# A change to a kernel

A Trainium2 kernel in Tile. Each change is traced through the code before it is run; then its result is given, and at the end why.

## The kernel

This version passes the check below.

~~~python
from contextlib import ExitStack
import concourse.bass as bass
import concourse.tile as tile
from concourse import mybir
from concourse.masks import make_identity
from concourse._compat import with_exitstack
F32 = mybir.dt.float32
AF = mybir.ActivationFunctionType
ALU = mybir.AluOpType
AX = mybir.AxisListType
PSUM = bass.MemoryType.PSUM
EPS = 1e-5
MAX_REL = 16
MASKED = -1e30
ORDER = (7, 1, 6, 0, 5, 3, 4, 2)
@with_exitstack
def tile_attn_ffn_block(
    ctx: ExitStack,
    tc: tile.TileContext,
    x: bass.AP,
    Wq: bass.AP,
    Wk: bass.AP,
    Wv: bass.AP,
    Wp: bass.AP,
    bp: bass.AP,
    rel_table: bass.AP,
    W_r: bass.AP,
    W_k: bass.AP,
    W_v: bass.AP,
    mu_r: bass.AP,
    mu_k: bass.AP,
    out: bass.AP,
):
    nc = tc.nc
    B, T, C = x.shape
    H, _, D = Wq.shape
    P = 128
    NT = T // P
    NC = C // P
    NPAIR = H // 2
    NCP = NT // 2
    CT = 2 * P
    HB = 512
    BW = P + MAX_REL
    WL = P - 1 + BW
    QD = 32
    NQ = P // QD
    QSCALE = D**-0.5
    assert (NT, NC) == (8, 2)
    const = ctx.enter_context(tc.tile_pool(name="const", bufs=1))
    ctx.enter_context(tc.manual_schedule())
    ident = const.tile([P, P], F32, name="ident")
    make_identity(nc, ident)
    wp_sb = const.tile([P, NPAIR, C], F32, name="wp_sb")
    wrT = const.tile([P, NC, C], F32, name="wrT")
    wkT = const.tile([P, NC, C], F32, name="wkT")
    wvT = const.tile([P, NC, C], F32, name="wvT")
    bp_bc = const.tile([P, C], F32, name="bp_bc")
    mu = const.tile([P, 2, NC], F32, name="mu")
    onem = const.tile([P, 2, NC], F32, name="onem")
    bm = const.tile([P, H, BW], F32, name="bm")
    mhalf = const.tile([P, 2], F32, name="mhalf")
    nc.gpsimd.memset(mhalf, -0.5)
    dram = ctx.enter_context(tc.tile_pool(name="dram", bufs=1, space=bass.MemoryType.DRAM))
    ps_l = ctx.enter_context(tc.tile_pool(name="ps_l", bufs=1, space=PSUM))
    ps_h = ctx.enter_context(tc.tile_pool(name="ps_h", bufs=1, space=PSUM))
    ps_m = ctx.enter_context(tc.tile_pool(name="ps_m", bufs=2, space=PSUM))
    small = ctx.enter_context(tc.tile_pool(name="small", bufs=4))
    ins = ctx.enter_context(tc.tile_pool(name="ins", bufs=2))
    acts = ctx.enter_context(tc.tile_pool(name="acts", bufs=2))
    def pm_tile(name):
        return ps_m.tile([P, HB], F32, tag="pm", name=name)
    def load_rows(b, c, what):
        t = ins.tile(
            [P, 2, C], F32, tag=what, name=f"{what}_{b}_{c}", bufs=2 if what == "xin" else 1
        )
        nc.sync.dma_start(
            t, x[b, c * CT : (c + 1) * CT, :].rearrange("(n p) c -> p n c", p=P)
        )
        return t
    def load_weights(pr):
        res = []
        for name, w in (("wq", Wq), ("wk", Wk)):
            t = ins.tile([P, NC, P], F32, tag=name, name=f"{name}_{pr}")
            for cc in range(NC):
                nc.sync.dma_start(
                    t[:, cc, :].rearrange("p (h d) -> p h d", d=D),
                    w[2 * pr : 2 * pr + 2, cc * P : (cc + 1) * P, :].rearrange("h p d -> p h d"),
                )
            res.append(t)
        t = ins.tile([P, 2, NC, D], F32, tag="wv", name=f"wv_{pr}")
        nc.sync.dma_start(
            t.rearrange("p h c d -> p (h c) d"),
            Wv[2 * pr : 2 * pr + 2].rearrange("h (c p) d -> p (h c) d", p=P),
        )
        res.append(t)
        return res
    def norm_stats(src, what):
        st = small.tile([P, 2, 6], F32, tag="st", name=f"st_{what}")
        mv = small.tile([P, 2, 2], F32, tag="mv", name=f"mv_{what}")
        for i in range(2):
            nc.vector.bn_stats(st[:, i, :], src[:, i, :])
            nc.vector.bn_aggr(mv[:, i, :], st[:, i, :])
        ve = small.tile([P, 2], F32, tag="ve", name=f"ve_{what}")
        nc.vector.tensor_scalar(ve, mv[:, :, 1], EPS, None, ALU.add)
        rs = small.tile([P, 2], F32, tag="rs", name=f"rs_{what}")
        nc.gpsimd.tensor_tensor(rs, ve, mhalf, ALU.pow)
        nb = small.tile([P, 2], F32, tag="nb", name=f"nb_{what}")
        nc.vector.scalar_tensor_tensor(nb, mv[:, :, 0], -1.0, rs, ALU.mult, ALU.mult)
        return rs, nb
    def normed(dst, src, rn):
        rs, nb = rn
        for i in range(2):
            nc.gpsimd.tensor_scalar(
                dst[:, i, :], src[:, i, :], rs[:, i : i + 1], nb[:, i : i + 1], ALU.mult, ALU.add
            )
    def turned(dst, src, what):
        pm = pm_tile(f"pm_t_{what}")
        pmv = pm.rearrange("p (c t) -> p c t", c=NC)
        for k in range(2):
            for cc in range(NC):
                nc.tensor.transpose(
                    pmv[:, cc, k * P : (k + 1) * P], src[:, k, cc * P : (cc + 1) * P], ident
                )
        nc.scalar.copy(dst, pmv)
    first_rows = [load_rows(0, c, "xin") for c in range(2)]
    first_w = load_weights(0)
    with tc.tile_pool(name="prep", bufs=1) as prep:
        tab = prep.tile([P, MAX_REL + 1, H], F32, name="tab")
        nc.scalar.dma_start(
            tab.rearrange("p k h -> p (k h)"),
            rel_table[0 : MAX_REL + 1, :].rearrange("k h -> (k h)").partition_broadcast(P),
        )
        raws = []
        for src in (W_r, W_k, W_v):
            raw = prep.tile([P, NC, C], F32, tag="raw", name="raw", bufs=3)
            nc.scalar.dma_start(raw, src.rearrange("(k p) c -> p k c", p=P))
            raws.append(raw)
        nc.scalar.dma_start(bp_bc, bp.partition_broadcast(P))
        for i, m in enumerate((mu_r, mu_k)):
            nc.scalar.dma_start(mu[:, i, :], m.rearrange("(k p) -> p k", p=P))
        line = prep.tile([P, H, WL], F32, name="line")
        nc.gpsimd.memset(line[:, :, 0:P], 0.0)
        nc.gpsimd.memset(line[:, :, P + MAX_REL : WL], MASKED)
        nc.vector.tensor_tensor(
            line[:, :, P : P + MAX_REL],
            tab[:, 1 : MAX_REL + 1, :].rearrange("p k h -> p h k"),
            tab[:, 0:1, :].rearrange("p k h -> p h k").to_broadcast([P, H, MAX_REL]),
            ALU.subtract,
        )
        skew = dram.tile([P, H * WL], F32, name="skew")
        nc.sync.dma_start(skew, line.rearrange("p h w -> p (h w)"))
        moved = bass.AP(
            tensor=skew.tensor,
            offset=skew.offset + P - 1,
            ap=[[H * WL - 1, P], [WL, H], [1, BW]],
        )
        nc.sync.dma_start(bm, moved)
        nc.vector.tensor_scalar(onem, mu, -1.0, 1.0, ALU.mult, ALU.add)
        for raw, dst, scale in zip(raws, (wrT, wkT, wvT), (1.0, 1.0, 0.5)):
            pm = pm_tile("pm_w")
            pmv = pm.rearrange("p (c t) -> p c t", c=NC)
            for cc in range(NC):
                for dd in range(NC):
                    nc.tensor.transpose(
                        pmv[:, cc, dd * P : (dd + 1) * P], raw[:, dd, cc * P : (cc + 1) * P], ident
                    )
            nc.scalar.mul(dst, pmv, scale)
    nc.sync.dma_start(wp_sb, Wp.rearrange("(k p) c -> p k c", p=P))
    turnp = ctx.enter_context(tc.tile_pool(name="turnp", bufs=1))
    turn_l = turnp.tile([P, NT, NQ, 2, 2, QD], F32, name="turn_l")
    nc.vector.memset(turn_l[:, NT - 1, :, 0, :, :], 0.0)
    def stages_in(b, halves):
        for c in range(NCP):
            box = {}
            def s0(c=c, box=box):
                box["x"] = first_rows[c] if b == 0 and c < 2 else load_rows(b, c, "xin")
            def s1(c=c, box=box):
                box["rn"] = norm_stats(box["x"], f"in_{b}_{c}")
            def s2(c=c, box=box):
                xn = acts.tile([P, 2, C], F32, tag="xn", name=f"xn_in_{b}_{c}")
                normed(xn, box["x"], box["rn"])
                box["xn"] = xn
            def s3(c=c, box=box):
                if c % 2 == 0:
                    halves.append(
                        acts.tile([P, NC, HB], F32, tag=f"xnT{c // 2}", name=f"xnT_{b}_{c // 2}")
                    )
                o = (c % 2) * CT
                turned(halves[c // 2][:, :, o : o + CT], box["xn"], f"in_{b}_{c}")
            yield from (s0, s1, s2, s3)
    def stages_out(b, c, oT, ys):
        box = {}
        def s0():
            box["x"] = load_rows(b, c, "xre")
            box["ao"] = acts.tile([P, 2, C], F32, tag="ao", name=f"ao_{b}_{c}")
        def mm(k):
            def go():
                pm = pm_tile(f"pm_p_{b}_{c}_{k}")
                for pr in range(NPAIR):
                    nc.tensor.matmul(
                        pm[:, :C],
                        oT[pr, c][:, k * P : (k + 1) * P],
                        wp_sb[:, pr, :],
                        start=(pr == 0),
                        stop=(pr == NPAIR - 1),
                    )
                nc.vector.tensor_tensor(box["ao"][:, k, :], pm[:, :C], bp_bc, ALU.add)
            return go
        def s3():
            box["rn"] = norm_stats(box["ao"], f"ao_{b}_{c}")
        def s4():
            y = acts.tile([P, 2, C], F32, tag=f"y{c}", name=f"y_{b}_{c}", bufs=1)
            normed(y, box["ao"], box["rn"])
            nc.gpsimd.tensor_tensor(y, y, box["x"], ALU.add)
            ys[c] = y
        return [s0, mm(0), mm(1), s3, s4]
    def stages_ffn(b, c, ys, carry):
        box = {}
        def s0():
            box["rn"] = norm_stats(ys[c], f"y_{b}_{c}")
        def s1():
            box["yn"] = acts.tile([P, 2, C], F32, tag="xn", name=f"yn_{b}_{c}")
            normed(box["yn"], ys[c], box["rn"])
        def s2():
            ynT = acts.tile([P, NC, CT + 1], F32, tag="ynT", name=f"ynT_{b}_{c}", bufs=1)
            if c == 0:
                nc.gpsimd.memset(ynT[:, :, 0], 0.0)
            else:
                nc.gpsimd.tensor_copy(ynT[:, :, 0], carry[0])
            turned(ynT[:, :, 1 : CT + 1], box["yn"], f"y_{b}_{c}")
            if c + 1 < NCP:
                carry[:] = [small.tile([P, NC], F32, tag="carry", name=f"carry_{b}_{c}")]
                nc.gpsimd.tensor_copy(carry[0], ynT[:, :, CT])
            box["ynT"] = ynT
        def mix(w, name):
            def go():
                ynT = box["ynT"]
                t = acts.tile([P, NC, CT], F32, tag=name, name=f"{name}_{b}_{c}", bufs=1)
                for cc in range(NC):
                    nc.scalar.mul(t[:, cc, :], ynT[:, cc, 0:CT], onem[:, w, cc : cc + 1])
                    nc.vector.scalar_tensor_tensor(
                        t[:, cc, :],
                        ynT[:, cc, 1 : CT + 1],
                        mu[:, w, cc : cc + 1],
                        t[:, cc, :],
                        ALU.mult,
                        ALU.add,
                    )
                box[name] = t
            return go
        def keys():
            pm = pm_tile(f"pm_k_{b}_{c}")
            pmv = pm.rearrange("p (k f) -> p k f", k=2)
            for dd in range(NC):
                for cc in range(NC):
                    nc.tensor.matmul(
                        pmv[:, dd, :],
                        wkT[:, cc, dd * P : (dd + 1) * P],
                        box["xk"][:, cc, :],
                        start=(cc == 0),
                        stop=(cc == NC - 1),
                    )
            ka = acts.tile([P, NC, CT], F32, tag="ka", name=f"ka_{b}_{c}", bufs=1)
            nc.scalar.activation(ka, pmv, AF.Relu)
            nc.gpsimd.tensor_tensor(ka, ka, ka, ALU.mult)
            box["ka"] = ka
        def second(lhs, w, what):
            pm = pm_tile(f"pm_{what}_{b}_{c}")
            pmv = pm.rearrange("p (k f) -> p k f", k=2)
            for kk in range(2):
                for cc in range(NC):
                    nc.tensor.matmul(
                        pmv[:, kk, :],
                        lhs[:, cc, kk * P : (kk + 1) * P],
                        w[:, cc, :],
                        start=(cc == 0),
                        stop=(cc == NC - 1),
                    )
            return pmv
        def gate():
            r = acts.tile([P, 2, C], F32, tag="r", name=f"r_{b}_{c}", bufs=1)
            nc.scalar.activation(r, second(box["xr"], wrT, "r"), AF.Tanh, scale=0.5)
            box["r"] = r
        def values():
            f = acts.tile([P, 2, C], F32, tag="ao", name=f"f_{b}_{c}")
            nc.vector.scalar_tensor_tensor(
                f, box["r"], 1.0, second(box["ka"], wvT, "v"), ALU.add, ALU.mult
            )
            box["f"] = f
        def s8():
            box["rn2"] = norm_stats(box["f"], f"f_{b}_{c}")
        def s9():
            f = box["f"]
            normed(f, f, box["rn2"])
            nc.gpsimd.tensor_tensor(f, f, ys[c], ALU.add)
            nc.sync.dma_start(
                out[b, c * CT : (c + 1) * CT, :].rearrange("(n p) c -> p n c", p=P), f
            )
        return [s0, s1, s2, mix(1, "xk"), mix(0, "xr"), keys, gate, values, s8, s9]
    def project(b, pr, name, w, g, half, dst, scale):
        pm = pm_tile(f"pm_{name}_{b}_{pr}_{g}")
        for cc in range(NC):
            nc.tensor.matmul(
                pm, w[:, cc, :], half[:, cc, :], start=(cc == 0), stop=(cc == NC - 1)
            )
        nc.scalar.mul(dst[:, g * HB : (g + 1) * HB], pm, scale)
    def project_v(b, pr, w, g, half, v):
        pm = pm_tile(f"pm_v_{b}_{pr}_{g}")
        pmv = pm.rearrange("p (k f) -> p k f", f=P)
        for k in range(NT // 2):
            for cc in range(NC):
                nc.tensor.matmul(
                    pmv[:, k, :],
                    half[:, cc, k * P : (k + 1) * P],
                    w[:, :, cc, :],
                    start=(cc == 0),
                    stop=(cc == NC - 1),
                )
        nc.scalar.copy(v[:, g * NT // 2 : (g + 1) * NT // 2, :], pmv)
    def scores(st, tb):
        n = (tb + 1) * P
        pool, size, tag = (ps_l, T, "sl") if n > HB else (ps_h, HB, "sh")
        s = pool.tile([P, 2, size], F32, tag=tag, name=f"s_{st['what']}_{tb}")
        for c0 in range(0, n, HB):
            c1 = min(n, c0 + HB)
            for hh in range(2):
                rows = slice(hh * D, (hh + 1) * D)
                nc.tensor.matmul(
                    s[:, hh, c0:c1],
                    st["q"][rows, tb * P : (tb + 1) * P],
                    st["k"][rows, c0:c1],
                    start=True,
                    stop=True,
                )
        return s
    def attend(st, k, o):
        pm = pm_tile(f"pm_o_{st['what']}_{k}")
        d = st["d"][k]
        long = 2 * k + 2 > NT // 2
        for jt in range(2 * k + 2):
            for hh in range(2):
                rows = slice(hh * D, (hh + 1) * D)
                if not long:
                    t0 = 0 if jt <= 2 * k else 1
                    dst = pm[rows, t0 * P : CT].rearrange("p (t j) -> p t j", j=P)
                    src = d[:, jt, t0:2, hh, :]
                elif jt <= 2 * k:
                    dst = pm[rows, :CT].rearrange("p (g j) -> p g j", j=QD)
                    src = d[:, jt, :, :, hh, :].rearrange("p q t j -> p (q t) j")
                else:
                    dst = pm[rows, :CT].rearrange("p (q t j) -> p q t j", t=2, j=QD)[:, :, 1, :]
                    src = d[:, jt, :, 1, hh, :]
                nc.tensor.matmul(
                    dst,
                    st["v"][:, jt, rows],
                    src,
                    start=(jt == 0),
                    stop=(jt == 2 * k + 1),
                )
        if long:
            nc.scalar.copy(
                o.rearrange("p (t q j) -> p t q j", t=2, j=QD),
                pm[:, :CT].rearrange("p (q t j) -> p t q j", t=2, j=QD),
            )
        else:
            nc.scalar.copy(o, pm[:, :CT])
    units = [(b, pr) for b in range(B) for pr in range(NPAIR)]
    NU = len(units)
    xnT = {b: [] for b in range(B)}
    oT = {b: {} for b in range(B)}
    ys = {b: {} for b in range(B)}
    state = {}
    weights = {0: first_w}
    def unit(u):
        if u not in state:
            b, pr = units[u]
            state[u] = {
                "what": f"{b}_{pr}",
                "q": acts.tile([P, T], F32, tag="q", name=f"q_{b}_{pr}"),
                "k": acts.tile([P, T], F32, tag="k", name=f"k_{b}_{pr}"),
                "v": acts.tile([P, NT, P], F32, tag="v", name=f"v_{b}_{pr}"),
                "d": {},
            }
        return state[u]
    def do_qk(u, name, g):
        if u < NU:
            b, pr = units[u]
            i, scale = {"q": (0, QSCALE), "k": (1, 1.0)}[name]
            project(b, pr, name, weights[u][i], g, xnT[b][g], unit(u)[name], scale)
    def do_v(u, g):
        b, pr = units[u]
        project_v(b, pr, weights[u][2], g, xnT[b][g], unit(u)["v"])
    def do_av(u, k):
        if u >= 0:
            b, pr = units[u]
            o = acts.tile([P, CT], F32, tag=f"oT{k}", name=f"oT_{b}_{pr}_{k}", bufs=NPAIR + 1)
            attend(state[u], k, o)
            oT[b][pr, k] = o
    def soft_a(u, tb, s):
        n = (tb + 1) * P
        w = min(n, BW)
        pr = units[u][1]
        nc.vector.tensor_tensor(
            s[:, :, n - w : n], s[:, :, n - w : n], bm[:, 2 * pr : 2 * pr + 2, BW - w :], ALU.add
        )
        nmax = small.tile([P, 2], F32, tag="nmax", name=f"nmax_{u}_{tb}")
        nc.vector.tensor_reduce(nmax, s[:, :, :n], AX.X, ALU.max, negate=True)
        tot = small.tile([P, 2], F32, tag="tot", name=f"tot_{u}_{tb}")
        return {"u": u, "tb": tb, "s": s, "nmax": nmax, "tot": tot, "p": []}
    def soft_exp(z, hh):
        n = (z["tb"] + 1) * P
        size, tag = (T, "pl") if n > HB else (HB, "ph")
        p = acts.tile([P, size], F32, tag=tag, name=f"p_{z['u']}_{z['tb']}_{hh}", bufs=3)
        nc.scalar.activation(
            p[:, :n],
            z["s"][:, hh, :n],
            AF.Exp,
            bias=z["nmax"][:, hh : hh + 1],
            scale=1.0,
            accum_out=z["tot"][:, hh : hh + 1],
        )
        z["p"].append(p)
    def soft_scale(z):
        n = (z["tb"] + 1) * P
        rcp = small.tile([P, 2], F32, tag="rcp", name=f"rcp_{z['u']}_{z['tb']}")
        nc.vector.reciprocal(rcp, z["tot"])
        for hh in range(2):
            p = z["p"][hh]
            nc.gpsimd.tensor_scalar(
                p[:, :n], p[:, :n], rcp[:, hh : hh + 1], 1.0, ALU.mult, ALU.mult
            )
    def turn_long(z, hh):
        tb = z["tb"]
        n = (tb + 1) * P
        nc.vector.transpose(
            turn_l[:, : tb + 1, :, tb % 2, hh, :].rearrange("p a r j -> p (a r) j"),
            z["p"][hh][:, :n].rearrange("p (a j) -> p a j", j=QD),
        )
    def shuffle(u, k):
        nj = 2 * k + 2
        d = turnp.tile([P, NT, NQ, 2, 2, QD], F32, tag="dl", name=f"d_{u}_{k}")
        for r in range(NQ):
            for q in range(NQ):
                nc.sync.dma_start(
                    d[r * QD : (r + 1) * QD, :nj, q, :, :, :].rearrange("p a t h j -> p a (t h j)"),
                    turn_l[q * QD : (q + 1) * QD, :nj, r, :, :, :].rearrange(
                        "p a t h j -> p a (t h j)"
                    ),
                )
        state[u]["d"][k] = d
    def turn_short(z):
        tb, u = z["tb"], z["u"]
        k, m = tb // 2, tb + 1
        if tb % 2:
            state[u]["d"][k] = turnp.tile(
                [P, NT // 2, 2, 2, P], F32, tag="dh", name=f"d_{u}_{k}"
            )
        d = state[u]["d"][k]
        both = 2 * m * P <= HB
        for hh in range(2):
            if hh == 0 or not both:
                pm = pm_tile(f"pm_x_{u}_{tb}_{hh}")
                pmv = pm.rearrange("p (a j) -> p a j", j=P)
            o = hh * m if both else 0
            for j in range(m):
                nc.tensor.transpose(pmv[:, o + j, :], z["p"][hh][:, j * P : (j + 1) * P], ident)
            if not both:
                nc.scalar.copy(d[:, :m, tb % 2, hh, :], pmv[:, :m, :])
        if both:
            nc.scalar.copy(
                d[:, :m, tb % 2, :, :], pmv[:, : 2 * m, :].rearrange("p (h a) j -> p a h j", h=2)
            )
    steps = [(u, tb) for u in range(NU) for tb in ORDER]
    def run_all(stages):
        for s in stages:
            s()
    run_all(stages_in(0, xnT[0]))
    for name in "kq":
        for g in range(2):
            do_qk(0, name, g)
    out_q, ffn_q, in_q, carry = [], [], [], []
    started = [False] * B
    live = {}
    live[0] = scores(unit(0), ORDER[0])
    soft = {}
    for i in range(len(steps) + 2):
        u, it = divmod(i, NT)
        b = min(u, NU - 1) // NPAIR
        pr = u % NPAIR
        if i + 1 < len(steps):
            nu, ntb = steps[i + 1]
            live[i + 1] = scores(unit(nu), ntb)
        fill = []
        if it == 0 and u < NU:
            fill = [lambda: do_v(u, 0)]
            if u + 1 < NU:
                weights[u + 1] = load_weights(units[u + 1][1])
            if pr == 0 and b + 1 < B:
                in_q = list(stages_in(b + 1, xnT[b + 1]))
        elif it == 1 and u < NU:
            fill = [lambda: do_v(u, 1)]
        elif it == 2:
            fill = [lambda: do_av(u - 1, 2)]
        elif it == 3:
            fill = [lambda: do_av(u - 1, 1)]
        elif it == 4:
            fill = [lambda: do_qk(u + 1, "k", 0), lambda: do_qk(u + 1, "q", 1)]
        elif it == 5:
            fill = [lambda: do_qk(u + 1, "k", 1)]
        elif it == 6:
            fill = [lambda: do_av(u, 3), lambda: do_qk(u + 1, "q", 0)]
        elif it == 7:
            fill = [lambda: do_av(u, 0)]
        if fill:
            fill[0]()
        if i < len(steps):
            soft[i] = soft_a(*steps[i], live.pop(i))
            soft_exp(soft[i], 0)
        for f in fill[1:]:
            f()
        if i < len(steps):
            soft_exp(soft[i], 1)
        if 0 <= i - 1 < len(steps):
            soft_scale(soft[i - 1])
        if i - 2 >= 0:
            z = soft.pop(i - 2)
            if z["tb"] >= NT // 2:
                for hh in range(2):
                    turn_long(z, hh)
                if z["tb"] % 2 == 0:
                    shuffle(z["u"], z["tb"] // 2)
            else:
                turn_short(z)
        done = None
        if it in (6, 7) and pr == NPAIR - 1 and u < NU:
            done = (b, 3 if it == 6 else 0)
        elif it in (2, 3) and pr == 0 and u > 0 and u < NU:
            done = (b - 1, 2 if it == 2 else 1)
        if ffn_q and it != 6:
            ffn_q.pop(0)()
        if out_q:
            out_q.pop(0)()
            if 0 in ys[turn_of] and not ffn_q and not started[turn_of]:
                started[turn_of] = True
                for c in range(NCP):
                    ffn_q += stages_ffn(turn_of, c, ys[turn_of], carry)
        if done:
            turn_of = done[0]
            out_q += stages_out(*done, oT[done[0]], ys[done[0]])
        if in_q and it % 2 == 1:
            in_q.pop(0)()
        if u < NU and it == 3 and pr == NPAIR - 1:
            run_all(in_q)
            in_q = []
    run_all(out_q)
    b = B - 1
    for k in (2, 1):
        do_av(NU - 1, k)
    for k in (2, 1):
        run_all(stages_out(b, k, oT[b], ys[b]))
    for c in [] if started[b] else range(NCP):
        run_all(stages_ffn(b, c, ys[b], carry))
    run_all(ffn_q)
_INS = [
    "L0_attn_x",
    "L0_attn_Wq",
    "L0_attn_Wk",
    "L0_attn_Wv",
    "L0_attn_Wp",
    "L0_attn_bp",
    "L0_attn_rel_table",
    "L0_ffn_W_r",
    "L0_ffn_W_k",
    "L0_ffn_W_v",
    "L0_ffn_mu_r",
    "L0_ffn_mu_k",
]
_OUTS = [((8, 1024, 256), "float32")]
def kernel(**inputs):
    import numpy as _np
    import concourse.bacc as _bacc
    import concourse.tile as _tile
    from concourse import mybir as _mybir
    from concourse.bass_utils import run_bass_kernel_spmd as _run
    nc = _bacc.Bacc("TRN2", target_bir_lowering=False, num_devices=1)
    arrays, args = {}, []
    for name in _INS:
        a = _np.ascontiguousarray(inputs[name])
        arrays[f"in_{name}_dram"] = a
        args.append(nc.dram_tensor(f"in_{name}_dram", a.shape, _mybir.dt.from_np(a.dtype), kind="ExternalInput").ap())
    for i, (shape, dtype) in enumerate(_OUTS):
        dt = _mybir.dt.from_np(_np.dtype(dtype))
        args.append(nc.dram_tensor(f"out_{i}_dram", shape, dt, kind="ExternalOutput").ap())
    with _tile.TileContext(nc) as tc:
        tile_attn_ffn_block(tc, *args)
    r = _run(nc, [arrays], core_ids=[0])
    got = tuple(r.results[0][f"out_{i}_dram"] for i in range(len(_OUTS)))
    return got[0]
~~~

## The check

Each version is built for the chip and then run in the instruction-level simulator with its race detector on. The run must end, and the outputs must be finite and agree with the reference within bounds. A version can fail by a data race, a semaphore race, a deadlock, NaN or inf, wrong values, a read of memory that it has not written, or a refusal by the build. The simulator fills memory that was never written with NaN and refuses most reads of bytes that still belong to an earlier tile. Tile gives a tile its slot at its first write; tiles of one tag take their slots in the order in which the code first writes them, while other ready work may be reordered; a deadlock over slots is found when the kernel is built.

## Change 1, to the kernel above

~~~diff
--- before.py
+++ after.py
@@ -78,38 +78,42 @@
             t, x[b, c * CT : (c + 1) * CT, :].rearrange("(n p) c -> p n c", p=P)
         )
         return t
-    def load_weights(pr):
+    def load_wqk(pr):
         res = []
         for name, w in (("wq", Wq), ("wk", Wk)):
-            t = ins.tile([P, NC, P], F32, tag=name, name=f"{name}_{pr}")
+            t = ins.tile([P, NC, P], F32, tag=name, name=f"{name}_{pr}", bufs=1)
             for cc in range(NC):
                 nc.sync.dma_start(
                     t[:, cc, :].rearrange("p (h d) -> p h d", d=D),
                     w[2 * pr : 2 * pr + 2, cc * P : (cc + 1) * P, :].rearrange("h p d -> p h d"),
                 )
             res.append(t)
-        t = ins.tile([P, 2, NC, D], F32, tag="wv", name=f"wv_{pr}")
+        return res
+    def load_wv(pr):
+        t = ins.tile([P, 2, NC, D], F32, tag="wv", name=f"wv_{pr}", bufs=1)
         nc.sync.dma_start(
             t.rearrange("p h c d -> p (h c) d"),
             Wv[2 * pr : 2 * pr + 2].rearrange("h (c p) d -> p (h c) d", p=P),
         )
-        res.append(t)
-        return res
+        return [t]
     def norm_stats(src, what):
         st = small.tile([P, 2, 6], F32, tag="st", name=f"st_{what}")
         mv = small.tile([P, 2, 2], F32, tag="mv", name=f"mv_{what}")
         for i in range(2):
             nc.vector.bn_stats(st[:, i, :], src[:, i, :])
+        for i in range(2):
             nc.vector.bn_aggr(mv[:, i, :], st[:, i, :])
         ve = small.tile([P, 2], F32, tag="ve", name=f"ve_{what}")
         nc.vector.tensor_scalar(ve, mv[:, :, 1], EPS, None, ALU.add)
+        nm = small.tile([P, 2], F32, tag="nm", name=f"nm_{what}")
+        nc.vector.tensor_scalar(nm, mv[:, :, 0], -1.0, None, ALU.mult)
+        return ve, nm
+    def normed(dst, src, rn, what):
+        ve, nm = rn
         rs = small.tile([P, 2], F32, tag="rs", name=f"rs_{what}")
         nc.gpsimd.tensor_tensor(rs, ve, mhalf, ALU.pow)
         nb = small.tile([P, 2], F32, tag="nb", name=f"nb_{what}")
-        nc.vector.scalar_tensor_tensor(nb, mv[:, :, 0], -1.0, rs, ALU.mult, ALU.mult)
-        return rs, nb
-    def normed(dst, src, rn):
-        rs, nb = rn
+        nc.gpsimd.tensor_tensor(nb, nm, rs, ALU.mult)
         for i in range(2):
             nc.gpsimd.tensor_scalar(
                 dst[:, i, :], src[:, i, :], rs[:, i : i + 1], nb[:, i : i + 1], ALU.mult, ALU.add
@@ -123,105 +127,60 @@
                     pmv[:, cc, k * P : (k + 1) * P], src[:, k, cc * P : (cc + 1) * P], ident
                 )
         nc.scalar.copy(dst, pmv)
-    first_rows = [load_rows(0, c, "xin") for c in range(2)]
-    first_w = load_weights(0)
-    with tc.tile_pool(name="prep", bufs=1) as prep:
-        tab = prep.tile([P, MAX_REL + 1, H], F32, name="tab")
-        nc.scalar.dma_start(
-            tab.rearrange("p k h -> p (k h)"),
-            rel_table[0 : MAX_REL + 1, :].rearrange("k h -> (k h)").partition_broadcast(P),
-        )
-        raws = []
-        for src in (W_r, W_k, W_v):
-            raw = prep.tile([P, NC, C], F32, tag="raw", name="raw", bufs=3)
-            nc.scalar.dma_start(raw, src.rearrange("(k p) c -> p k c", p=P))
-            raws.append(raw)
-        nc.scalar.dma_start(bp_bc, bp.partition_broadcast(P))
-        for i, m in enumerate((mu_r, mu_k)):
-            nc.scalar.dma_start(mu[:, i, :], m.rearrange("(k p) -> p k", p=P))
-        line = prep.tile([P, H, WL], F32, name="line")
-        nc.gpsimd.memset(line[:, :, 0:P], 0.0)
-        nc.gpsimd.memset(line[:, :, P + MAX_REL : WL], MASKED)
-        nc.vector.tensor_tensor(
-            line[:, :, P : P + MAX_REL],
-            tab[:, 1 : MAX_REL + 1, :].rearrange("p k h -> p h k"),
-            tab[:, 0:1, :].rearrange("p k h -> p h k").to_broadcast([P, H, MAX_REL]),
-            ALU.subtract,
-        )
-        skew = dram.tile([P, H * WL], F32, name="skew")
-        nc.sync.dma_start(skew, line.rearrange("p h w -> p (h w)"))
-        moved = bass.AP(
-            tensor=skew.tensor,
-            offset=skew.offset + P - 1,
-            ap=[[H * WL - 1, P], [WL, H], [1, BW]],
-        )
-        nc.sync.dma_start(bm, moved)
-        nc.vector.tensor_scalar(onem, mu, -1.0, 1.0, ALU.mult, ALU.add)
-        for raw, dst, scale in zip(raws, (wrT, wkT, wvT), (1.0, 1.0, 0.5)):
-            pm = pm_tile("pm_w")
-            pmv = pm.rearrange("p (c t) -> p c t", c=NC)
-            for cc in range(NC):
-                for dd in range(NC):
-                    nc.tensor.transpose(
-                        pmv[:, cc, dd * P : (dd + 1) * P], raw[:, dd, cc * P : (cc + 1) * P], ident
-                    )
-            nc.scalar.mul(dst, pmv, scale)
-    nc.sync.dma_start(wp_sb, Wp.rearrange("(k p) c -> p k c", p=P))
-    turnp = ctx.enter_context(tc.tile_pool(name="turnp", bufs=1))
-    turn_l = turnp.tile([P, NT, NQ, 2, 2, QD], F32, name="turn_l")
-    nc.vector.memset(turn_l[:, NT - 1, :, 0, :, :], 0.0)
-    def stages_in(b, halves):
-        for c in range(NCP):
-            box = {}
-            def s0(c=c, box=box):
-                box["x"] = first_rows[c] if b == 0 and c < 2 else load_rows(b, c, "xin")
-            def s1(c=c, box=box):
-                box["rn"] = norm_stats(box["x"], f"in_{b}_{c}")
-            def s2(c=c, box=box):
-                xn = acts.tile([P, 2, C], F32, tag="xn", name=f"xn_in_{b}_{c}")
-                normed(xn, box["x"], box["rn"])
-                box["xn"] = xn
-            def s3(c=c, box=box):
-                if c % 2 == 0:
-                    halves.append(
-                        acts.tile([P, NC, HB], F32, tag=f"xnT{c // 2}", name=f"xnT_{b}_{c // 2}")
-                    )
-                o = (c % 2) * CT
-                turned(halves[c // 2][:, :, o : o + CT], box["xn"], f"in_{b}_{c}")
-            yield from (s0, s1, s2, s3)
+    def stages_in(b, c, halves):
+        box = {}
+        def s0():
+            box["x"] = load_rows(b, c, "xin")
+        def s1():
+            box["rn"] = norm_stats(box["x"], f"in_{b}_{c}")
+        def s2():
+            box["xn"] = acts.tile([P, 2, C], F32, tag="xn", name=f"xn_in_{b}_{c}")
+            normed(box["xn"], box["x"], box["rn"], f"in_{b}_{c}")
+        def s3():
+            if c % 2 == 0:
+                halves.append(
+                    acts.tile([P, NC, HB], F32, tag=f"xnT{c // 2}", name=f"xnT_{b}_{c // 2}")
+                )
+            o = (c % 2) * CT
+            turned(halves[c // 2][:, :, o : o + CT], box["xn"], f"in_{b}_{c}")
+        return [s0, s1, s2, s3]
     def stages_out(b, c, oT, ys):
         box = {}
+        def mm(k):
+            box["pm"] = pm_tile(f"pm_p_{b}_{c}_{k}")
+            for pr in range(NPAIR):
+                nc.tensor.matmul(
+                    box["pm"][:, :C],
+                    oT[pr, c][:, k * P : (k + 1) * P],
+                    wp_sb[:, pr, :],
+                    start=(pr == 0),
+                    stop=(pr == NPAIR - 1),
+                )
+        def bias(k):
+            nc.vector.tensor_tensor(box["ao"][:, k, :], box["pm"][:, :C], bp_bc, ALU.add)
         def s0():
             box["x"] = load_rows(b, c, "xre")
             box["ao"] = acts.tile([P, 2, C], F32, tag="ao", name=f"ao_{b}_{c}")
-        def mm(k):
-            def go():
-                pm = pm_tile(f"pm_p_{b}_{c}_{k}")
-                for pr in range(NPAIR):
-                    nc.tensor.matmul(
-                        pm[:, :C],
-                        oT[pr, c][:, k * P : (k + 1) * P],
-                        wp_sb[:, pr, :],
-                        start=(pr == 0),
-                        stop=(pr == NPAIR - 1),
-                    )
-                nc.vector.tensor_tensor(box["ao"][:, k, :], pm[:, :C], bp_bc, ALU.add)
-            return go
+            mm(0)
+        def s1():
+            bias(0)
+            mm(1)
+        def s2():
+            bias(1)
+            box["rn"] = norm_stats(box["ao"], f"ao_{b}_{c}")
         def s3():
-            box["rn"] = norm_stats(box["ao"], f"ao_{b}_{c}")
-        def s4():
             y = acts.tile([P, 2, C], F32, tag=f"y{c}", name=f"y_{b}_{c}", bufs=1)
-            normed(y, box["ao"], box["rn"])
+            normed(y, box["ao"], box["rn"], f"ao_{b}_{c}")
             nc.gpsimd.tensor_tensor(y, y, box["x"], ALU.add)
             ys[c] = y
-        return [s0, mm(0), mm(1), s3, s4]
+        return [s0, s1, s2, s3]
     def stages_ffn(b, c, ys, carry):
         box = {}
         def s0():
             box["rn"] = norm_stats(ys[c], f"y_{b}_{c}")
         def s1():
             box["yn"] = acts.tile([P, 2, C], F32, tag="xn", name=f"yn_{b}_{c}")
-            normed(box["yn"], ys[c], box["rn"])
+            normed(box["yn"], ys[c], box["rn"], f"y_{b}_{c}")
         def s2():
             ynT = acts.tile([P, NC, CT + 1], F32, tag="ynT", name=f"ynT_{b}_{c}", bufs=1)
             if c == 0:
@@ -229,27 +188,29 @@
             else:
                 nc.gpsimd.tensor_copy(ynT[:, :, 0], carry[0])
             turned(ynT[:, :, 1 : CT + 1], box["yn"], f"y_{b}_{c}")
+            box["ynT"] = ynT
+        def s3():
+            ynT = box["ynT"]
             if c + 1 < NCP:
                 carry[:] = [small.tile([P, NC], F32, tag="carry", name=f"carry_{b}_{c}")]
                 nc.gpsimd.tensor_copy(carry[0], ynT[:, :, CT])
-            box["ynT"] = ynT
-        def mix(w, name):
-            def go():
-                ynT = box["ynT"]
+            for w, name in ((1, "xk"), (0, "xr")):
                 t = acts.tile([P, NC, CT], F32, tag=name, name=f"{name}_{b}_{c}", bufs=1)
                 for cc in range(NC):
                     nc.scalar.mul(t[:, cc, :], ynT[:, cc, 0:CT], onem[:, w, cc : cc + 1])
+                box[name] = t
+        def s4():
+            for w, name in ((1, "xk"), (0, "xr")):
+                for cc in range(NC):
                     nc.vector.scalar_tensor_tensor(
-                        t[:, cc, :],
-                        ynT[:, cc, 1 : CT + 1],
+                        box[name][:, cc, :],
+                        box["ynT"][:, cc, 1 : CT + 1],
                         mu[:, w, cc : cc + 1],
-                        t[:, cc, :],
+                        box[name][:, cc, :],
                         ALU.mult,
                         ALU.add,
                     )
-                box[name] = t
-            return go
-        def keys():
+        def s5():
             pm = pm_tile(f"pm_k_{b}_{c}")
             pmv = pm.rearrange("p (k f) -> p k f", k=2)
             for dd in range(NC):
@@ -261,10 +222,8 @@
                         start=(cc == 0),
                         stop=(cc == NC - 1),
                     )
-            ka = acts.tile([P, NC, CT], F32, tag="ka", name=f"ka_{b}_{c}", bufs=1)
-            nc.scalar.activation(ka, pmv, AF.Relu)
-            nc.gpsimd.tensor_tensor(ka, ka, ka, ALU.mult)
-            box["ka"] = ka
+            box["ka"] = acts.tile([P, NC, CT], F32, tag="ka", name=f"ka_{b}_{c}", bufs=1)
+            nc.scalar.activation(box["ka"], pmv, AF.Relu)
         def second(lhs, w, what):
             pm = pm_tile(f"pm_{what}_{b}_{c}")
             pmv = pm.rearrange("p (k f) -> p k f", k=2)
@@ -278,26 +237,26 @@
                         stop=(cc == NC - 1),
                     )
             return pmv
-        def gate():
-            r = acts.tile([P, 2, C], F32, tag="r", name=f"r_{b}_{c}", bufs=1)
-            nc.scalar.activation(r, second(box["xr"], wrT, "r"), AF.Tanh, scale=0.5)
-            box["r"] = r
-        def values():
+        def s6():
+            nc.gpsimd.tensor_tensor(box["ka"], box["ka"], box["ka"], ALU.mult)
+            box["r"] = acts.tile([P, 2, C], F32, tag="xk", name=f"r_{b}_{c}", bufs=1)
+            nc.scalar.activation(box["r"], second(box["xr"], wrT, "r"), AF.Tanh, scale=0.5)
+        def s7():
+            box["pv"] = second(box["ka"], wvT, "v")
+        def s8():
             f = acts.tile([P, 2, C], F32, tag="ao", name=f"f_{b}_{c}")
-            nc.vector.scalar_tensor_tensor(
-                f, box["r"], 1.0, second(box["ka"], wvT, "v"), ALU.add, ALU.mult
-            )
+            nc.vector.scalar_tensor_tensor(f, box["r"], 1.0, box["pv"], ALU.add, ALU.mult)
             box["f"] = f
-        def s8():
-            box["rn2"] = norm_stats(box["f"], f"f_{b}_{c}")
+            box["rn2"] = norm_stats(f, f"f_{b}_{c}")
         def s9():
             f = box["f"]
-            normed(f, f, box["rn2"])
+            normed(f, f, box["rn2"], f"f_{b}_{c}")
             nc.gpsimd.tensor_tensor(f, f, ys[c], ALU.add)
+        def s10():
             nc.sync.dma_start(
-                out[b, c * CT : (c + 1) * CT, :].rearrange("(n p) c -> p n c", p=P), f
+                out[b, c * CT : (c + 1) * CT, :].rearrange("(n p) c -> p n c", p=P), box["f"]
             )
-        return [s0, s1, s2, mix(1, "xk"), mix(0, "xr"), keys, gate, values, s8, s9]
+        return [s0, s1, s2, s3, s4, s5, s6, s7, s8, s9, s10]
     def project(b, pr, name, w, g, half, dst, scale):
         pm = pm_tile(f"pm_{name}_{b}_{pr}_{g}")
         for cc in range(NC):
@@ -371,7 +330,7 @@
     oT = {b: {} for b in range(B)}
     ys = {b: {} for b in range(B)}
     state = {}
-    weights = {0: first_w}
+    weights = {}
     def unit(u):
         if u not in state:
             b, pr = units[u]
@@ -394,10 +353,11 @@
     def do_av(u, k):
         if u >= 0:
             b, pr = units[u]
-            o = acts.tile([P, CT], F32, tag=f"oT{k}", name=f"oT_{b}_{pr}_{k}", bufs=NPAIR + 1)
+            o = acts.tile([P, CT], F32, tag=f"oT{k}", name=f"oT_{b}_{pr}_{k}", bufs=NPAIR)
             attend(state[u], k, o)
             oT[b][pr, k] = o
-    def soft_a(u, tb, s):
+    def soft_max(i, s):
+        u, tb = steps[i]
         n = (tb + 1) * P
         w = min(n, BW)
         pr = units[u][1]
@@ -407,29 +367,27 @@
         nmax = small.tile([P, 2], F32, tag="nmax", name=f"nmax_{u}_{tb}")
         nc.vector.tensor_reduce(nmax, s[:, :, :n], AX.X, ALU.max, negate=True)
         tot = small.tile([P, 2], F32, tag="tot", name=f"tot_{u}_{tb}")
-        return {"u": u, "tb": tb, "s": s, "nmax": nmax, "tot": tot, "p": []}
-    def soft_exp(z, hh):
-        n = (z["tb"] + 1) * P
-        size, tag = (T, "pl") if n > HB else (HB, "ph")
-        p = acts.tile([P, size], F32, tag=tag, name=f"p_{z['u']}_{z['tb']}_{hh}", bufs=3)
-        nc.scalar.activation(
-            p[:, :n],
-            z["s"][:, hh, :n],
-            AF.Exp,
-            bias=z["nmax"][:, hh : hh + 1],
-            scale=1.0,
-            accum_out=z["tot"][:, hh : hh + 1],
-        )
-        z["p"].append(p)
+        return {"u": u, "tb": tb, "n": n, "s": s, "nmax": nmax, "tot": tot, "p": []}
+    def soft_exp(z):
+        size, tag, bufs = (T, "pl", 4) if z["n"] > HB else (HB, "ph", 3)
+        for hh in range(2):
+            p = acts.tile([P, size], F32, tag=tag, name=f"p_{z['u']}_{z['tb']}_{hh}", bufs=bufs)
+            nc.scalar.activation(
+                p[:, : z["n"]],
+                z["s"][:, hh, : z["n"]],
+                AF.Exp,
+                bias=z["nmax"][:, hh : hh + 1],
+                scale=1.0,
+                accum_out=z["tot"][:, hh : hh + 1],
+            )
+            z["p"].append(p)
+    def soft_rcp(z):
+        z["rcp"] = small.tile([P, 2], F32, tag="rcp", name=f"rcp_{z['u']}_{z['tb']}")
+        nc.vector.reciprocal(z["rcp"], z["tot"])
     def soft_scale(z):
-        n = (z["tb"] + 1) * P
-        rcp = small.tile([P, 2], F32, tag="rcp", name=f"rcp_{z['u']}_{z['tb']}")
-        nc.vector.reciprocal(rcp, z["tot"])
         for hh in range(2):
-            p = z["p"][hh]
-            nc.gpsimd.tensor_scalar(
-                p[:, :n], p[:, :n], rcp[:, hh : hh + 1], 1.0, ALU.mult, ALU.mult
-            )
+            p = z["p"][hh][:, : z["n"]]
+            nc.gpsimd.tensor_scalar(p, p, z["rcp"][:, hh : hh + 1], 1.0, ALU.mult, ALU.mult)
     def turn_long(z, hh):
         tb = z["tb"]
         n = (tb + 1) * P
@@ -439,7 +397,7 @@
         )
     def shuffle(u, k):
         nj = 2 * k + 2
-        d = turnp.tile([P, NT, NQ, 2, 2, QD], F32, tag="dl", name=f"d_{u}_{k}")
+        d = turnp.tile([P, nj, NQ, 2, 2, QD], F32, tag=f"d{k}", name=f"d_{u}_{k}")
         for r in range(NQ):
             for q in range(NQ):
                 nc.sync.dma_start(
@@ -472,72 +430,125 @@
                 d[:, :m, tb % 2, :, :], pmv[:, : 2 * m, :].rearrange("p (h a) j -> p a h j", h=2)
             )
     steps = [(u, tb) for u in range(NU) for tb in ORDER]
-    def run_all(stages):
-        for s in stages:
-            s()
-    run_all(stages_in(0, xnT[0]))
-    for name in "kq":
-        for g in range(2):
-            do_qk(0, name, g)
+    def run(*lists, lag=0):
+        n = max(len(s) + i * lag for i, s in enumerate(lists))
+        for t in range(n):
+            for i, s in enumerate(lists):
+                if 0 <= t - i * lag < len(s):
+                    s[t - i * lag]()
+    live = {}
+    with tc.tile_pool(name="prep", bufs=1) as prep:
+        tab = prep.tile([P, MAX_REL + 1, H], F32, name="tab")
+        nc.scalar.dma_start(
+            tab.rearrange("p k h -> p (k h)"),
+            rel_table[0 : MAX_REL + 1, :].rearrange("k h -> (k h)").partition_broadcast(P),
+        )
+        first = [stages_in(0, c, xnT[0]) for c in range(NCP)]
+        for c in range(2):
+            first[c].pop(0)()
+        weights[0] = load_wqk(0) + load_wv(0)
+        raws = []
+        for src in (W_r, W_k, W_v):
+            raw = prep.tile([P, NC, C], F32, tag="raw", name="raw", bufs=3)
+            nc.scalar.dma_start(raw, src.rearrange("(k p) c -> p k c", p=P))
+            raws.append(raw)
+        nc.scalar.dma_start(bp_bc, bp.partition_broadcast(P))
+        for i, m in enumerate((mu_r, mu_k)):
+            nc.scalar.dma_start(mu[:, i, :], m.rearrange("(k p) -> p k", p=P))
+        line = prep.tile([P, H, WL], F32, name="line")
+        nc.gpsimd.memset(line[:, :, 0:P], 0.0)
+        nc.gpsimd.memset(line[:, :, P + MAX_REL : WL], MASKED)
+        run(first[0], first[1], lag=1)
+        nc.vector.tensor_tensor(
+            line[:, :, P : P + MAX_REL],
+            tab[:, 1 : MAX_REL + 1, :].rearrange("p k h -> p h k"),
+            tab[:, 0:1, :].rearrange("p k h -> p h k").to_broadcast([P, H, MAX_REL]),
+            ALU.subtract,
+        )
+        for c in range(2, NCP):
+            first[c].pop(0)()
+        skew = dram.tile([P, H * WL], F32, name="skew")
+        nc.sync.dma_start(skew, line.rearrange("p h w -> p (h w)"))
+        moved = bass.AP(
+            tensor=skew.tensor,
+            offset=skew.offset + P - 1,
+            ap=[[H * WL - 1, P], [WL, H], [1, BW]],
+        )
+        nc.sync.dma_start(bm, moved)
+        do_qk(0, "k", 0)
+        do_qk(0, "q", 0)
+        run(first[2], first[3], lag=1)
+        do_qk(0, "k", 1)
+        do_qk(0, "q", 1)
+        weights[1] = load_wqk(1)
+        live[0] = scores(unit(0), ORDER[0])
+        nc.vector.tensor_scalar(onem, mu, -1.0, 1.0, ALU.mult, ALU.add)
+        for raw, dst, scale in zip(raws, (wrT, wkT, wvT), (1.0, 1.0, 0.5)):
+            pm = pm_tile("pm_w")
+            pmv = pm.rearrange("p (c t) -> p c t", c=NC)
+            for cc in range(NC):
+                for dd in range(NC):
+                    nc.tensor.transpose(
+                        pmv[:, cc, dd * P : (dd + 1) * P], raw[:, dd, cc * P : (cc + 1) * P], ident
+                    )
+            nc.scalar.mul(dst, pmv, scale)
+    nc.sync.dma_start(wp_sb, Wp.rearrange("(k p) c -> p k c", p=P))
+    turnp = ctx.enter_context(tc.tile_pool(name="turnp", bufs=1))
+    turn_l = turnp.tile([P, NT, NQ, 2, 2, QD], F32, name="turn_l")
+    nc.vector.memset(turn_l[:, NT - 1, :, 0, :, :], 0.0)
+    soft = {0: soft_max(0, live.pop(0))}
     out_q, ffn_q, in_q, carry = [], [], [], []
     started = [False] * B
-    live = {}
-    live[0] = scores(unit(0), ORDER[0])
-    soft = {}
+    turn_of = -1
     for i in range(len(steps) + 2):
         u, it = divmod(i, NT)
-        b = min(u, NU - 1) // NPAIR
-        pr = u % NPAIR
+        b, pr = divmod(u, NPAIR)
         if i + 1 < len(steps):
             nu, ntb = steps[i + 1]
             live[i + 1] = scores(unit(nu), ntb)
-        fill = []
+        if it == 2 and u + 1 < NU:
+            weights[u + 1] += load_wv(units[u + 1][1])
+        if it == 7 and u + 2 < NU:
+            weights[u + 2] = load_wqk(units[u + 2][1])
+        if it == 0 and pr == 0 and b + 1 < B:
+            in_q = sum((stages_in(b + 1, c, xnT[b + 1]) for c in range(NCP)), [])
+        if i < len(steps):
+            soft_exp(soft[i])
+        if i < len(steps) and i % 2:
+            soft_rcp(soft[i])
+        if i + 1 < len(steps):
+            soft[i + 1] = soft_max(i + 1, live.pop(i + 1))
+        if i < len(steps) and i % 2 == 0:
+            soft_rcp(soft[i])
+        if i < len(steps):
+            soft_scale(soft[i])
+        old = soft.pop(i - 2) if i >= 2 else None
+        if old and i % 2 == 0:
+            for hh in range(2):
+                turn_long(old, hh)
+            if old["tb"] % 2 == 0:
+                shuffle(old["u"], old["tb"] // 2)
         if it == 0 and u < NU:
-            fill = [lambda: do_v(u, 0)]
-            if u + 1 < NU:
-                weights[u + 1] = load_weights(units[u + 1][1])
-            if pr == 0 and b + 1 < B:
-                in_q = list(stages_in(b + 1, xnT[b + 1]))
+            do_v(u, 0)
+            do_qk(u + 1, "k", 0)
         elif it == 1 and u < NU:
-            fill = [lambda: do_v(u, 1)]
+            do_v(u, 1)
         elif it == 2:
-            fill = [lambda: do_av(u - 1, 2)]
+            do_av(u - 1, 3)
         elif it == 3:
-            fill = [lambda: do_av(u - 1, 1)]
+            do_av(u - 1, 1)
         elif it == 4:
-            fill = [lambda: do_qk(u + 1, "k", 0), lambda: do_qk(u + 1, "q", 1)]
+            do_qk(u + 1, "k", 1)
         elif it == 5:
-            fill = [lambda: do_qk(u + 1, "k", 1)]
+            do_qk(u + 1, "q", 1)
         elif it == 6:
-            fill = [lambda: do_av(u, 3), lambda: do_qk(u + 1, "q", 0)]
-        elif it == 7:
-            fill = [lambda: do_av(u, 0)]
-        if fill:
-            fill[0]()
-        if i < len(steps):
-            soft[i] = soft_a(*steps[i], live.pop(i))
-            soft_exp(soft[i], 0)
-        for f in fill[1:]:
-            f()
-        if i < len(steps):
-            soft_exp(soft[i], 1)
-        if 0 <= i - 1 < len(steps):
-            soft_scale(soft[i - 1])
-        if i - 2 >= 0:
-            z = soft.pop(i - 2)
-            if z["tb"] >= NT // 2:
-                for hh in range(2):
-                    turn_long(z, hh)
-                if z["tb"] % 2 == 0:
-                    shuffle(z["u"], z["tb"] // 2)
-            else:
-                turn_short(z)
-        done = None
-        if it in (6, 7) and pr == NPAIR - 1 and u < NU:
-            done = (b, 3 if it == 6 else 0)
-        elif it in (2, 3) and pr == 0 and u > 0 and u < NU:
-            done = (b - 1, 2 if it == 2 else 1)
-        if ffn_q and it != 6:
+            do_qk(u + 1, "q", 0)
+            do_av(u - 1, 2)
+        if old and i % 2:
+            turn_short(old)
+        if it == 7:
+            do_av(u, 0)
+        if ffn_q:
             ffn_q.pop(0)()
         if out_q:
             out_q.pop(0)()
@@ -545,23 +556,21 @@
                 started[turn_of] = True
                 for c in range(NCP):
                     ffn_q += stages_ffn(turn_of, c, ys[turn_of], carry)
+        done = None
+        if it == 7 and pr == NPAIR - 1:
+            done = (b, 0)
+        elif it in (2, 3, 6) and pr == 0 and 0 < u < NU:
+            done = (b - 1, {2: 3, 3: 1, 6: 2}[it])
         if done:
             turn_of = done[0]
             out_q += stages_out(*done, oT[done[0]], ys[done[0]])
         if in_q and it % 2 == 1:
             in_q.pop(0)()
-        if u < NU and it == 3 and pr == NPAIR - 1:
-            run_all(in_q)
-            in_q = []
-    run_all(out_q)
     b = B - 1
-    for k in (2, 1):
+    for k in (3, 1, 2):
         do_av(NU - 1, k)
-    for k in (2, 1):
-        run_all(stages_out(b, k, oT[b], ys[b]))
-    for c in [] if started[b] else range(NCP):
-        run_all(stages_ffn(b, c, ys[b], carry))
-    run_all(ffn_q)
+    run(out_q, *(stages_out(b, k, oT[b], ys[b]) for k in (3, 1, 2)), lag=2)
+    run(*(stages_ffn(b, c, ys[b], carry) for c in range(NCP)), lag=3)
 _INS = [
     "L0_attn_x",
     "L0_attn_Wq",
~~~

### Trace

1. Hunks in order.
 - Loads: `load_wqk`/`load_wv` replace `load_weights`; tags `wq`, `wk`, `wv` drop to one slot.
 - Norms: `norm_stats` returns `ve, nm`; `normed` forms `rs` and `nb` on GpSimd; new tag `nm`.
 - Prologue moves below the helpers, with staggered `run`.
 - `stages_out`: 4 stages; `mm(k)` fills a `pm` tile in one stage, `bias(k)` reads it in the next.
 - `stages_ffn`: 11 stages; `pv` spans s7 to s8; `r` takes tag `xk`.
 - `oT` has NPAIR slots; `pl` 4, `ph` 3; tags `d3`, `d2` replace `dl`.
 - Main loop: after `scores` and the weight loads come both exps, then `soft_rcp` and `soft_max(i+1)` (in this order for odd i, the other way round for even i), `soft_scale`, the turn or fill work, `turn_short`, and the queues. `run_all(in_q)` goes.

2. Weights in one slot. `load_wqk` for u+2 is issued at it 7 of u, after the last `do_qk(u+1, "q", 0)` at it 6. `load_wv` for u+1 comes at it 2, after `do_v(u, 1)` at it 1. `weights[u + 1] +=` finds the list made at it 7 of u-1, or `weights[1]` from the prologue. Reuse follows the last readers.

3. New operands. `nm`, `rs`, `nb` and `mhalf` are SBUF tiles, so GpSimd never meets PSUM. `rs` is written by the pow before the multiply reads it. In `s6`, `r` under tag `xk` follows `s5`, the last reader of the old `xk`. These close.

4. Removed `run_all(in_q)`. H is not printed. The old code popped FFN stages in 7 of 8 iterations, and started a batch only when `ffn_q` was empty while `out_q` still popped. With NPAIR = 4, 40 stages need about 46 iterations against 32 per batch, and batch 1 would be skipped; the passing version therefore points to NPAIR of 6 or more. The 16 input stages go four per unit and end within four units, before `do_qk` of the next batch. 44 FFN stages fit 48 or 64 iterations. No unwritten `xnT` read follows.

5. Space, with H = 16, in bytes per partition: const 25184; small 1408; ins 9216; acts 120864 (`oT` 32768, `pl` 16384, `ph` 6144, q/k/v 24576, the rest 40992); turnp 53248 (16384 + 16384 + 12288 + 8192). The sum is 209920. The Trainium skill's SBUF page gives about 208 KiB usable, leaving about 2,900. PSUM is 4 + 2 + 2 banks, unchanged.

6. `oT` with NPAIR slots. c = 0 is projected at its 0 and 1, c = 3 at its 4 and 5, c = 1 at its 0 and 1 of the next unit, c = 2 at its 4 and 5 there. The next batch first writes `oT3` at it 2, `oT1` at it 3, `oT2` at it 6 of that next unit and `oT0` at it 7 of the current one. Each comes after the matmuls of its predecessor.

7. `pl` with 4 slots. Long step i uses two slots, step i+2 the other two; step i+4 waits on `turn_long(i)`, issued at i+2. The VectorE `soft_rcp` of step i+2 does not depend on that turn. Closed by `(T, "pl", 4)`.

8. `ph` with 3 slots. Short step i holds two tiles until `turn_short` in iteration i+2, and the exps of i+2 are written earlier in that iteration. The hh = 0 exp takes the third slot. The hh = 1 exp must wait until the PE transposes of `turn_short(i)` have read a tile. Does anything those transposes need stand behind that exp?

9. Ordinary it 1: `do_v(u, 1)` takes one `pm` slot. `turn_short` of tb = 2 (m = 3, `both` false) takes the other, last used by `do_qk(u+1, "k", 0)` in it 0, whose ScalarE evacuation is ahead of the exp. The transposes run, the exp follows. No block here.

10. The trip with an output queued: u = NPAIR. At it 7 of the preceding unit `done = (b, 0)` is appended after the pop, so the first stage pops at the end of it 0: `mm(0)` writes `pm` tile A. Its reader, `bias(0)`, waits for the pop at the end of it 1.
 It 1, i = 8u+1, tb = 1, odd:
 - ScalarE: `soft_exp(soft[i])`, hh = 0 then hh = 1; the latter needs a `ph` slot.
 - VectorE: `if i < len(steps) and i % 2: soft_rcp(soft[i])`, then `soft_max(i+1)`, later `bias(0)`.
 - PE: `do_v(u, 1)` into tile B, then the tb = 2 transposes into tile C.
 `ps_m` has `bufs=2`: A and B fill it, so C needs one of them released.

11. Release of A needs `bias(0)` on VectorE, behind `soft_rcp(i)`. That reciprocal reads `tot`, which exp hh = 1 must write. Exp hh = 1 needs a `ph` tile of step i-2 (tb = 2, n = 384, tag `ph`), freed only by transposes into C or its successor. Release of B needs the ScalarE copy in `project_v`, behind the same exp. Either way the ring closes: transposes → `pm` slot → bias (or copy) → rcp/exp → `ph` slot → transposes.

12. Did the old code have this? It issued `fill[0]` before the exps and `fill[1:]` before the second. `mm` and its bias add were in one stage, and the reciprocal was one iteration late. The ring is new.

13. Can reordering break it? `bias(0)` is ready after A's matmuls, so a scheduler free to lift it over `soft_rcp` would free A. `ctx.enter_context(tc.manual_schedule())` stands in the kernel and suggests code order per engine; its meaning is not printed. The skill's PSUM page says the ScalarE and VectorE queues are strict FIFO, so once emitted in code order nothing passes the blocked exp or reciprocal.

14. Does it recur? c = 3 `mm(0)` at it 4, then it 5 with `do_qk(u+1, "q", 1)` and `turn_short` of tb = 0, gives the same ring.

15. The tail: `run(out_q, ..., lag=2)` holds at most two `pm` tiles, and `ffn_q` is drained before the last batch. No fault there.

16. Weighing. Weights, `oT`, space and the input queue close. The slot ring of `ph` and `pm` in steps 10 and 11 is met at the first queued output stage and is certain if engines keep code order. The forecast is a deadlock over slots, most likely found by the build; the doubt is whether the scheduler may lift `bias(0)` or the `do_v` copy.

Verdict before the run: it deadlocks (chance of passing: 27 in 100).

### Result

The version deadlocked.

~~~text
DeadlockException: Deadlock detected!
Tile pm_o_0_0_0_528 (needed by I-529, InstMatmult from kernel.py::313) is waiting for a slot of tag 'pm' of pool 'ps_m' (bufs=2); all of that tag's slots are held by pm_x_0_3_0_515, pm_x_0_3_1_521.
Tile d_0_1_514 (needed by I-520, InstTensorCopy from kernel.py::427) is waiting for a slot of tag 'dh' of pool 'turnp' (bufs=1); all of that tag's slots are held by d_0_0_383.
If the tiles on a line above must be live at the same time, raise bufs= for their tag or give some of them another tag.
  line 604, in kernel: with _tile.TileContext(nc) as tc:
~~~

## Trying a fix

At it 7 of unit 0, `turn_short` of tb = 3 fills `pm_x_0_3_0` and `pm_x_0_3_1`, both `pm` slots. The copy I-520 needs the single `dh` slot, held by `d_0_0` until `do_av(0, 0)` reads it. The change put that call after `turn_short`, so its matmul I-529 finds no `pm` slot. It must come first, as before the change.
Two more rings need mending. Steps 10 and 11 find the `ph` ring; a fourth slot frees the exp without undoing the split stages. In the tail, lag 3 puts s4 of c+1 at turn 7 and s8 of c at turn 8. That s4 waits for `xk`, whose slot `r` of c holds until s8, behind it on VectorE. Lag 4 places s8 first and needs no space.

~~~diff
--- before.py
+++ after.py
@@ -370,5 +370,5 @@
         return {"u": u, "tb": tb, "n": n, "s": s, "nmax": nmax, "tot": tot, "p": []}
     def soft_exp(z):
-        size, tag, bufs = (T, "pl", 4) if z["n"] > HB else (HB, "ph", 3)
+        size, tag, bufs = (T, "pl", 4) if z["n"] > HB else (HB, "ph", 4)
         for hh in range(2):
             p = acts.tile([P, size], F32, tag=tag, name=f"p_{z['u']}_{z['tb']}_{hh}", bufs=bufs)
@@ -545,8 +545,8 @@
             do_qk(u + 1, "q", 0)
             do_av(u - 1, 2)
+        elif it == 7:
+            do_av(u, 0)
         if old and i % 2:
             turn_short(old)
-        if it == 7:
-            do_av(u, 0)
         if ffn_q:
             ffn_q.pop(0)()
@@ -571,5 +571,5 @@
         do_av(NU - 1, k)
     run(out_q, *(stages_out(b, k, oT[b], ys[b]) for k in (3, 1, 2)), lag=2)
-    run(*(stages_ffn(b, c, ys[b], carry) for c in range(NCP)), lag=3)
+    run(*(stages_ffn(b, c, ys[b], carry) for c in range(NCP)), lag=4)
 _INS = [
     "L0_attn_x",
~~~

With `do_av(u, 0)` first, `d_0_0` is released before `d_0_1` is written. Four `ph` slots let both exps use the tiles freed two iterations earlier. Lag 4 lets s8 of one chunk free `r` before s4 of the next. At H = 16 the extra 2048 bytes raise step 5's sum from 209920 to 211968, below about 212,800. That thin margin and an unseen slot ring are the remaining risks; a pass is more likely than not. Chance of passing: 80 in 100.

The patched version passed the check.

The run confirms that with the three hunks together the build finds no deadlock and the simulator passes the kernel; the patched version was not run on a chip. The second, which moves `do_av(u, 0)`, cures the reported cycle. It gives up the place behind the turn that the change gave to `do_av(u, 0)`; the others cost 2048 bytes and one stage of tail overlap, and neither was tested alone. "It must come first" is too strong: a second `dh` slot also breaks the cycle, but its 8192 bytes exceed step 5's margin at H = 16.

## Why change 1 failed

The rule that decides the case follows from the check's text and the message: a one-slot tag passes to a new tile only after the last reader of the old one. If that reader itself needs a slot that the new tile's producers hold, neither side can go on. Before the change `do_av(u, 0)` was `fill[0]` at it 7 and was issued ahead of `turn_short`.

On a chip. The build stops while the instructions are being ordered, so no program exists and nothing reaches a chip.

The trace in hindsight. Deadlock was forecast from another cause: the `dh` tag was never checked against the moved `do_av(u, 0)`. Steps 10 to 14 follow a `ph`/`pm` ring through `bias(0)`. The build stopped earlier, and the patched version adds the fourth `ph` slot, so no run shows that ring.

Step 16 forecasts the wrong place: "met at the first queued output stage". The cycle named is at it 7 of unit 0, before any output stage is queued.

Step 9 is false: "takes the other". For tb = 2, 2·3·128 = 768 > 512, so two `pm` tiles are taken. With three `ph` slots only the hh = 0 transposes can precede the exp, though these suffice to free a `ph` slot.

Step 15 is false: "No fault there". It leaves out the last call, `run(*(stages_ffn(b, c, ys[b], carry) for c in range(NCP)), lag=3)`, where the one-slot tag `xk`, shared by `r`, closes a further ring if VectorE keeps code order. No run shows that ring either, since the patched version has lag 4.

The space sum recounts to 209920 with H = 16, an assumption.

To carry over. When a consumer call is moved behind a producer that opens a new tile of a tag whose slots may all be held, check whether the last reader of the tile whose slot it needs still comes first in the code, and, if it does not, whether that reader needs a slot the producer holds.
